# A change to a kernel

A Trainium2 kernel in Tile for eight cores. Each change is traced through the code before it is run; then its result is given, and at the end why.

## The reference

~~~python
import numpy as np
import jax
import jax.numpy as jnp
def _softmax(x, axis=-1):
    return jax.nn.softmax(x, axis=axis)
def _gelu(x):
    return jax.nn.gelu(x, approximate=True)
def _silu(x):
    return jax.nn.silu(x)
def _sigmoid(x):
    return jax.nn.sigmoid(x)
def _layernorm(x, axis=-1, eps=1e-05):
    m = jnp.mean(x, axis=axis, keepdims=True)
    v = jnp.var(x, axis=axis, keepdims=True)
    return (x - m) / jnp.sqrt(v + eps)
def _scatter_add(tgt, idx, src, axis=0):
    return tgt.at[idx].add(src)
def _segment_sum(src, seg, n):
    return jax.ops.segment_sum(src, seg, n)
kernel_name = 'mk_seq_postln_d1_jaxref_r8_5fa99a'
def setup_float32(seed: int=0):
    np.random.seed(seed)
    _w = jnp.asarray
    def _L0_attn_setup():
        import jax, jax.numpy as jnp
        import numpy as np
        from jax import lax
        D_MODEL, D_STATE, D_CONV, EXPAND = (128, 16, 4, 2)
        D_INNER = EXPAND * D_MODEL
        B, L = (2, 256)
        key = jax.random.key(0)
        ks = jax.random.split(key, 8)
        s_in = 1.0 / np.sqrt(D_MODEL)
        s_xp = 1.0 / np.sqrt(D_INNER)
        x = jax.random.normal(ks[0], (B, L, D_MODEL), dtype=jnp.float32)
        W_in = jax.random.uniform(ks[1], (2 * D_INNER, D_MODEL), minval=-s_in, maxval=s_in)
        conv_w = jax.random.uniform(ks[2], (D_INNER, 1, D_CONV), minval=-0.5, maxval=0.5)
        conv_b = jax.random.uniform(ks[3], (D_INNER,), minval=-0.5, maxval=0.5)
        W_xproj = jax.random.uniform(ks[4], (1 + 2 * D_STATE, D_INNER), minval=-s_xp, maxval=s_xp)
        W_dt = jax.random.uniform(ks[5], (D_INNER, 1), minval=-1.0, maxval=1.0)
        b_dt = jax.random.uniform(ks[6], (D_INNER,), minval=-1.0, maxval=1.0)
        A_log = jnp.log(jnp.broadcast_to(jnp.arange(1, D_STATE + 1, dtype=jnp.float32), (D_INNER, D_STATE)))
        D = jnp.ones((D_INNER,), dtype=jnp.float32)
        W_out = jax.random.uniform(ks[7], (D_MODEL, D_INNER), minval=-s_xp, maxval=s_xp)
        return {'x': x, 'W_in': W_in, 'conv_w': conv_w, 'conv_b': conv_b, 'W_xproj': W_xproj, 'W_dt': W_dt, 'b_dt': b_dt, 'A_log': A_log, 'D': D, 'W_out': W_out}
    _L0_attn_in = _L0_attn_setup()
    def _L0_ffn_setup():
        import jax, jax.numpy as jnp
        import numpy as np
        D_MODEL = 128
        HIDDEN = 512
        N_EXPERTS = 8
        TOP_K = 2
        key = jax.random.key(0)
        k_x, k_r, k_w1, k_w2 = jax.random.split(key, 4)
        x = jax.random.normal(k_x, (2, 128, D_MODEL), dtype=jnp.float32)
        Wr = jax.random.normal(k_r, (D_MODEL, N_EXPERTS), dtype=jnp.float32) * 0.02
        W1 = jax.random.normal(k_w1, (N_EXPERTS, D_MODEL, HIDDEN), dtype=jnp.float32) * 0.02
        W2 = jax.random.normal(k_w2, (N_EXPERTS, HIDDEN, D_MODEL), dtype=jnp.float32) * 0.02
        return {'x': x, 'Wr': Wr, 'W1': W1, 'W2': W2}
    _L0_ffn_in = _L0_ffn_setup()
    _d = {'L0_attn_x': _L0_attn_in['x'], 'L0_attn_W_in': _L0_attn_in['W_in'], 'L0_attn_conv_w': _L0_attn_in['conv_w'], 'L0_attn_conv_b': _L0_attn_in['conv_b'], 'L0_attn_W_xproj': _L0_attn_in['W_xproj'], 'L0_attn_W_dt': _L0_attn_in['W_dt'], 'L0_attn_b_dt': _L0_attn_in['b_dt'], 'L0_attn_A_log': _L0_attn_in['A_log'], 'L0_attn_D': _L0_attn_in['D'], 'L0_attn_W_out': _L0_attn_in['W_out'], 'L0_ffn_Wr': _L0_ffn_in['Wr'], 'L0_ffn_W1': _L0_ffn_in['W1'], 'L0_ffn_W2': _L0_ffn_in['W2']}
    _x0 = _d['L0_attn_x']
    _d['L0_attn_x'] = jax.random.normal(jax.random.fold_in(jax.random.key(0), 1), (8, 512, 128), dtype=_x0.dtype)
    del _x0
    return _d
def reference_float32(L0_attn_x, L0_attn_W_in, L0_attn_conv_w, L0_attn_conv_b, L0_attn_W_xproj, L0_attn_W_dt, L0_attn_b_dt, L0_attn_A_log, L0_attn_D, L0_attn_W_out, L0_ffn_Wr, L0_ffn_W1, L0_ffn_W2):
    def _L0_attn_ref(x, W_in, conv_w, conv_b, W_xproj, W_dt, b_dt, A_log, D, W_out):
        import jax, jax.numpy as jnp
        import numpy as np
        from jax import lax
        D_MODEL, D_STATE, D_CONV, EXPAND = (128, 16, 4, 2)
        D_INNER = EXPAND * D_MODEL
        B, L = (2, 256)
        b, l, _ = x.shape
        d_state = A_log.shape[1]
        d_conv = conv_w.shape[-1]
        xz = x @ W_in.T
        x_in, z = jnp.split(xz, 2, axis=-1)
        lhs = jnp.pad(x_in.transpose(0, 2, 1), ((0, 0), (0, 0), (d_conv - 1, 0)))
        conv = lax.conv_general_dilated(lhs, conv_w, window_strides=(1,), padding='VALID', dimension_numbers=('NCW', 'OIW', 'NCW'), feature_group_count=conv_w.shape[0])
        x_conv = jax.nn.silu(conv.transpose(0, 2, 1) + conv_b)
        ssm_in = x_conv @ W_xproj.T
        dt_raw = ssm_in[..., :1]
        B_ssm = ssm_in[..., 1:1 + d_state]
        C_ssm = ssm_in[..., 1 + d_state:]
        delta = jax.nn.softplus(dt_raw @ W_dt.T + b_dt)
        A = -jnp.exp(A_log)
        deltaA = jnp.exp(delta[..., None] * A)
        deltaB_u = delta[..., None] * B_ssm[:, :, None, :] * x_conv[..., None]
        def step(h, inp):
            dA, dBu, c = inp
            h = dA * h + dBu
            y = jnp.einsum('bds,bs->bd', h, c)
            return (h, y)
        h0 = jnp.zeros((b, deltaA.shape[2], d_state), dtype=x.dtype)
        _, ys = lax.scan(step, h0, (deltaA.transpose(1, 0, 2, 3), deltaB_u.transpose(1, 0, 2, 3), C_ssm.transpose(1, 0, 2)))
        y = ys.transpose(1, 0, 2) + x_conv * D
        y = y * jax.nn.silu(z)
        return y @ W_out.T
    def _L0_ffn_ref(x, Wr, W1, W2):
        import jax, jax.numpy as jnp
        import numpy as np
        D_MODEL = 128
        HIDDEN = 512
        N_EXPERTS = 8
        TOP_K = 2
        B, S, D = x.shape
        flat = x.reshape(-1, D)
        logits = flat @ Wr
        top_vals, top_idx = jax.lax.top_k(logits, TOP_K)
        weights = jax.nn.softmax(top_vals, axis=-1)
        top1 = top_idx[:, 0]
        w_top1 = weights[:, 0]
        h = jax.nn.gelu(jnp.einsum('td,edh->teh', flat, W1), approximate=False)
        y = jnp.einsum('teh,ehd->ted', h, W2)
        y_sel = jnp.take_along_axis(y, top1[:, None, None], axis=1)[:, 0, :]
        out = (w_top1[:, None] * y_sel).reshape(B, S, D)
        return out
    x = L0_attn_x
    x = _layernorm(x + _L0_attn_ref(x, L0_attn_W_in, L0_attn_conv_w, L0_attn_conv_b, L0_attn_W_xproj, L0_attn_W_dt, L0_attn_b_dt, L0_attn_A_log, L0_attn_D, L0_attn_W_out), axis=-1)
    x = _layernorm(x + _L0_ffn_ref(x, L0_ffn_Wr, L0_ffn_W1, L0_ffn_W2), axis=-1)
    return x
_drawn_inputs = setup_float32
def setup_float32(seed=0):
    import zlib
    import numpy as np
    out = dict(_drawn_inputs(seed))
    spreads = {'L0_attn_D': (1.0, 0.6)}
    factors = {'L0_attn_W_xproj': 8.0, 'L0_attn_W_dt': 8.0, 'L0_attn_b_dt': 8.0, 'L0_attn_A_log': 8.0}
    for name, (base, spread) in spreads.items():
        noise = np.random.default_rng([zlib.crc32(name.encode()), seed]).standard_normal(out[name].shape)
        drawn = base * np.exp(spread * noise) if base else spread * noise
        out[name] = jnp.asarray(drawn.astype(out[name].dtype))
    for name, factor in factors.items():
        out[name] = (out[name] * factor).astype(out[name].dtype)
    return out
def setup_inputs():
    return {k: jnp.asarray(v).astype(jnp.bfloat16) for k, v in setup_float32(0).items()}
def reference(**inputs):
    out = reference_float32(**{k: v.astype(jnp.float32) for k, v in inputs.items()})
    return jax.tree.map(lambda v: v.astype(jnp.bfloat16), out)
~~~

## The kernel

This version passes the check below. Lines that stand in the diff are not repeated here, as marked.

~~~python
import concourse.bass as bass
from concourse import mybir
BF = mybir.dt.bfloat16
F32 = mybir.dt.float32
U32 = mybir.dt.uint32
Op = mybir.AluOpType
AF = mybir.ActivationFunctionType
P = 128
T = 512
NS = 16
# ... lines 11 to 17 stand in the diff
    first = [(0, 0), (1, 0)]
    for q in range(2, 8):
        first += [(q - 2, 1), (q, 0)]
    first += [(6, 1), (7, 1)]
    return first + [(q, 2) for q in range(8)] + [(q, 3) for q in range(8)]
def kernel(tc, ins, outs):
    nc = tc.nc
    V, S, G, PE, SP = nc.vector, nc.scalar, nc.gpsimd, nc.tensor, nc.sync
    x_in = ins["L0_attn_x"]
    out = outs[0]
    with tc.sbuf_pool(name="const", bufs=1) as cp, tc.sbuf_pool(name="work", bufs=2) as wp, \
            tc.tile_pool(name="dram", bufs=1, space=bass.MemoryType.DRAM) as dp, \
            tc.psum_pool(name="psd", bufs=3) as psd, tc.psum_pool(name="psy", bufs=1) as psy, \
            tc.psum_pool(name="psg", bufs=3) as psg, tc.manual_schedule():
        def gps(name="g"):
            return psg.tile([P, 512], F32, name=name, tag="g")
        def dps(name="d"):
# ... lines 35 to 58 stand in the diff
        V.memset(ones[:], 1.0)
        ident = cp.tile([P, P], BF, name="ident")
        G.affine_select(out=ident[:], in_=ones[:], compare_op=Op.is_equal, fill=0.0, base=0,
                        pattern=[[-1, P]], channel_multiplier=1)
        avg = cp.tile([P, P], BF, name="avg")
        V.memset(avg[:], 1.0 / P)
        iota8 = cp.tile([P, 8], F32, name="iota8")
        G.iota(iota8[:], pattern=[[1, 8]], base=0, channel_multiplier=0, allow_small_or_imprecise_dtypes=True)
        mhalf = cp.tile([P, 1], F32, name="mhalf")
        V.memset(mhalf[:], -0.5)
        xT = cp.tile([P, 3 + T], BF, name="xT")
        V.memset(xT[:, 0:3], 0.0)
        at = {}
        for g in range(4):
# ... lines 73 to 78 stand in the diff
        ps_x = gps("ps_xT")
# ... lines 80 to 129 stand in the diff
        for h in (1, 0):
            PE.matmul(ps_dt[:], wdt[:, h, :], xc[:, h, :], start=(h == 1), stop=(h == 0))
        bt = cp.tile([P, NT, NS], BF, name="bt")
        ps_bt = dps("ps_bt")
        for n in range(NT):
            for h in range(2):
                PE.matmul(ps_bt[:, n * NS:(n + 1) * NS], xc[:, h, n * P:(n + 1) * P], wxT[:, h, 1:17],
                          start=(h == 0), stop=(h == 1))
        V.tensor_copy(bt[:], ps_bt[:, :64].rearrange("p (n s) -> p n s", n=NT))
        ct = cp.tile([NS, T], BF, name="ct")
        ps_ct = dps("ps_ct")
        for h in range(2):
            PE.matmul(ps_ct[:NS, :], wxT[:, h, 17:33], xc[:, h, :], start=(h == 0), stop=(h == 1))
        V.tensor_copy(ct[:], ps_ct[:NS, :])
        c_d = dp.tile([NT, NS, P], BF, name="c_d")
        SP.dma_start(out=c_d[:].rearrange("n s t -> s n t"), in_=ct[:].rearrange("s (n t) -> s n t", n=NT))
        cb = []
        for n in range(NT):
            c = cp.tile([P, NS, P], BF, name=f"cb{n}")
            SP.dma_start(out=c[:], in_=c_d[n].unsqueeze(0).broadcast_to([P, NS, P]))
            cb.append(c)
        w1 = cp.tile([P, 8, 512], BF, name="w1")
        SP.dma_start(out=w1[:], in_=ins["L0_ffn_W1"].rearrange("e d h -> d e h"))
        w2 = cp.tile([P, 8, 4, P], BF, name="w2")
        SP.dma_start(out=w2[:], in_=ins["L0_ffn_W2"].rearrange("e (p c) d -> p e c d", c=4))
        delta = cp.tile([P, 2, T], F32, name="delta")
        dx = cp.tile([P, 2, T], BF, name="dx")
        dxT = cp.tile([P, NT, 2, P], BF, name="dxT")
        for h in range(2):
            S.activation(delta[:, h, :], ps_dt[:], AF.Softplus, bias=bdt[:, h:h + 1], scale=wdf[:, h:h + 1])
        diagB = cp.tile([P, NT, NS, P], BF, name="diagB")
        def diag_b(n, g):
            s0, s1 = 4 * g, 4 * g + 4
# ... lines 163 to 178 stand in the diff
            dv = delta[:, h, :].rearrange("p (n t) -> p n t", n=NT)[:, lo:hi, 1:]
            for s in range(4):
                S.activation(at[h, g][:, lo:hi, s, 1:], dv, AF.Exp, scale=nA[:, h, 4 * g + s:4 * g + s + 1])
        res = cp.tile([P, NT, P], BF, name="res")
        every = [cp.tile([P, 8, P], BF, name=f"every{n}") for n in range(NT)]
        hts = {}
        chs = [None] + [cp.tile([P, 8, 4], BF, name=f"ch{n}") for n in range(1, NT)]
        y02 = psy.tile([P, 2, 2, P], F32, name="y02", tag="y02")
        y13 = psy.tile([P, 2, 2, P], F32, name="y13", tag="y13")
        ys = [y02[:, 0], y13[:, 0], y02[:, 1], y13[:, 1]]
        dD = cp.tile([P, 2, P], BF, name="dD")
        idr = cp.tile([P, P + 8], BF, name="idr")
        woT = cp.tile([P, 2, P + 8], BF, name="woT")
        order = bank_order()
        last = {n: max(i for i, b in enumerate(order) if b[1] == n) for n in range(NT)}
        bg = {}
        def at_step(k, f, *a):
            bg.setdefault(k, []).append((f, a))
        def epi_weights():
            V.tensor_copy(idr[:, :P], ident[:])
            ps = gps("ps_wo")
            wov = wo[:].rearrange("m (d h) -> m h d", h=2)
            PE.matmul(ps[:, 272:280], avg[:], wr[:], start=True, stop=True)
            V.tensor_tensor(idr[:, P:], wr[:], ps[:, 272:280], Op.subtract)
            for h in range(2):
# ... lines 204 to 256 stand in the diff
            for q in range(2):
                px = gps("px")
# ... lines 259 to 269 stand in the diff
            d = st8[n]
            if e == 0:
                d["py"] = gps("py")
# ... lines 273 to 289 stand in the diff
        def a_firsts():
            for h in range(2):
                G.tensor_tensor(a0[:].rearrange("p n (g h) s -> p n h g s", h=2)[:, :, h],
                                delta[:, h, :].rearrange("p (n t) -> p n t", n=NT)[:, :, 0:1].unsqueeze(3).broadcast_to([P, NT, 4, 4]),
                                nA[:, h, :].rearrange("p (g s) -> p g s", g=4).unsqueeze(1).broadcast_to([P, NT, 4, 4]), Op.mult)
            S.activation(a0[:], a0[:], AF.Exp)
# ... lines 296 to 325 stand in the diff
        dbs = {}
        hcs = {}
# ... lines 328 to 333 stand in the diff
            q, n = order[p]
            h, g = q % 2, q // 2
            if g == 0:
                PE.matmul(ys[n][:, h, :], dD[:, h, :], xc[:, h, n * P:(n + 1) * P],
                          start=(h == 0), stop=False)
            for s in range(4):
# ... lines 340 to 379 stand in the diff
~~~

## The check

Each version is built for the chip and then run in the instruction-level simulator with its race detector on. The run must end, and the outputs must be finite and agree with the reference within bounds. A version can fail by a data race, a semaphore race, a deadlock, NaN or inf, wrong values, a read of memory that it has not written, or a refusal by the build. The simulator fills memory that was never written with NaN and refuses most reads of bytes that still belong to an earlier tile. Tile gives a tile its slot at its first write; tiles of one tag take their slots in the order in which the code first writes them, while other ready work may be reordered; a deadlock over slots is found when the kernel is built.

## Change 1, to the kernel above

~~~diff
--- before.py
+++ after.py
@@ -11,7 +11,7 @@
 NT = 4
 EPS = 1e-5
 LAG = 3
-WARM = 20
+WARM = 27
 def input_shard_spec():
     return {"L0_attn_x": (("core_a", "core_b", "hbm"), None, None)}
 def bank_order():
@@ -35,24 +35,24 @@
             return psd.tile([P, 512], F32, name=name, tag="db")
         x_tok = cp.tile([P, NT, P], BF, name="x_tok")
         SP.dma_start(out=x_tok[:], in_=x_in[0].rearrange("(p n) m -> p n m", n=NT))
+        alog = cp.tile([P, 2, NS], BF, name="alog")
+        S.dma_start(out=alog[:], in_=ins["L0_attn_A_log"].rearrange("(p h) s -> p h s", h=2))
+        cw = cp.tile([P, 2, 4], BF, name="cw")
+        SP.dma_start(out=cw[:], in_=ins["L0_attn_conv_w"].rearrange("(p h) o k -> p h (o k)", h=2))
         w_in = cp.tile([P, 2, 2, P], BF, name="w_in")
         S.dma_start(out=w_in[:], in_=ins["L0_attn_W_in"].rearrange("(z p h) m -> p z h m", z=2, h=2))
-        cw = cp.tile([P, 2, 4], BF, name="cw")
-        SP.dma_start(out=cw[:], in_=ins["L0_attn_conv_w"].rearrange("(p h) o k -> p h (o k)", h=2))
         wx = cp.tile([33, 2 * P], BF, name="wx")
-        S.dma_start(out=wx[:], in_=ins["L0_attn_W_xproj"][:, :])
-        alog = cp.tile([P, 2, NS], BF, name="alog")
-        SP.dma_start(out=alog[:], in_=ins["L0_attn_A_log"].rearrange("(p h) s -> p h s", h=2))
+        SP.dma_start(out=wx[:], in_=ins["L0_attn_W_xproj"][:, :])
         cbias = cp.tile([P, 2], BF, name="cbias")
         SP.dma_start(out=cbias[:], in_=ins["L0_attn_conv_b"].rearrange("(p h) -> p h", h=2))
         wdp = cp.tile([P, 2], BF, name="wdp")
         SP.dma_start(out=wdp[:], in_=ins["L0_attn_W_dt"].rearrange("(p h) o -> p (h o)", h=2))
         bdt = cp.tile([P, 2], BF, name="bdt")
         SP.dma_start(out=bdt[:], in_=ins["L0_attn_b_dt"].rearrange("(p h) -> p h", h=2))
+        wo = cp.tile([P, 2 * P], BF, name="wo")
+        SP.dma_start(out=wo[:], in_=ins["L0_attn_W_out"][:, :])
         dpar = cp.tile([P, 2], BF, name="dpar")
         SP.dma_start(out=dpar[:], in_=ins["L0_attn_D"].rearrange("(p h) -> p h", h=2))
-        wo = cp.tile([P, 2 * P], BF, name="wo")
-        SP.dma_start(out=wo[:], in_=ins["L0_attn_W_out"][:, :])
         wr = cp.tile([P, 8], BF, name="wr")
         SP.dma_start(out=wr[:], in_=ins["L0_ffn_Wr"][:, :])
         ones = cp.tile([P, P], BF, name="ones")
@@ -73,6 +73,10 @@
             for h in range(2):
                 at[h, g] = cp.tile([P, NT, 4, P], F32, name=f"a{h}{g}")
                 V.memset(at[h, g][:].rearrange("p n s t -> p (n s) t")[:, :, 0:1], 0.0)
+        nA = cp.tile([P, 2, NS], F32, name="nA")
+        S.activation(nA[:], alog[:], AF.Exp)
+        tiny = cp.tile([P, 1], F32, name="tiny")
+        S.activation(tiny[:], mhalf[:], AF.Silu)
         warm = dps("warm")
         for _ in range(WARM):
             PE.matmul(warm[:, :P], ones[:], ones[:], start=True, stop=True)
@@ -80,50 +84,45 @@
         for n in range(NT):
             PE.matmul(ps_x[:].rearrange("p (t n) -> p n t", n=NT)[:, n, :], x_tok[:, n, :], ident[:],
                       start=True, stop=True)
-        V.tensor_copy(xT[:, 3:259], ps_x[:, :256])
-        S.copy(xT[:, 259:], ps_x[:, 256:])
-        dk = cp.tile([P, 2, 4, P], BF, name="dk")
-        G.affine_select(out=dk[:, 1], in_=cw[:, 1, :].unsqueeze(2).broadcast_to([P, 4, P]),
-                        compare_op=Op.is_equal, fill=0.0, base=0, pattern=[[0, 4], [-1, P]], channel_multiplier=1)
-        V.tensor_tensor(dk[:, 0], ident[:].unsqueeze(1).broadcast_to([P, 4, P]),
-                        cw[:, 0, :].unsqueeze(2).broadcast_to([P, 4, P]), Op.mult)
+        V.tensor_copy(xT[:, 3:], ps_x[:])
         wz = cp.tile([P, 2, P], BF, name="wz")
         ps_w = gps("ps_wz")
         for h in range(2):
             PE.matmul(ps_w[:, h * P:(h + 1) * P], w_in[:, 1, h, :], ident[:], start=True, stop=True)
         S.copy(wz[:], ps_w[:, :256].rearrange("p (h d) -> p h d", h=2))
+        dk = cp.tile([P, 2, 4, P], BF, name="dk")
         wc = cp.tile([P, 2, 4, P], BF, name="wc")
         pw = [gps("ps_wc0"), dps("ps_wc1")]
         for h in (1, 0):
+            G.affine_select(out=dk[:, h], in_=cw[:, h, :].unsqueeze(2).broadcast_to([P, 4, P]),
+                            compare_op=Op.is_equal, fill=0.0, base=0, pattern=[[0, 4], [-1, P]], channel_multiplier=1)
             for k in range(4):
                 PE.matmul(pw[h][:, k * P:(k + 1) * P], w_in[:, 0, h, :], dk[:, h, k, :], start=True, stop=True)
         S.copy(wc[:, 1], pw[1][:].rearrange("p (k d) -> p k d", k=4))
+        V.tensor_scalar(nA[:], nA[:], -1.0, None, Op.mult)
+        wxT = cp.tile([P, 2, 33], BF, name="wxT")
+        wdt = cp.tile([P, 2, P], BF, name="wdt")
+        ps_wx = dps("ps_wx")
+        wxv = wx[:].rearrange("j (d h) -> j h d", h=2)
+        for h in range(2):
+            PE.matmul(ps_wx[:, h * 33:(h + 1) * 33], wxv[:, h, :], ident[:33, :33], start=True, stop=True)
+            PE.matmul(ps_wx[:, 128 + h * P:128 + (h + 1) * P], wxv[0:1, h, :], ones[0:1, :], start=True, stop=True)
         V.tensor_copy(wc[:, 0], pw[0][:].rearrange("p (k d) -> p k d", k=4))
-        nA = cp.tile([P, 2, NS], F32, name="nA")
-        S.activation(nA[:], alog[:], AF.Exp)
+        V.tensor_copy(wdt[:], ps_wx[:, 128:384].rearrange("p (h d) -> p h d", h=2))
+        V.tensor_copy(wxT[:], ps_wx[:, :66].rearrange("p (h d) -> p h d", h=2))
+        wdf = cp.tile([P, 2], F32, name="wdf")
+        V.tensor_copy(wdf[:], wdp[:])
         xc = cp.tile([P, 2, T], BF, name="xc")
         sz = cp.tile([P, 2, T], BF, name="sz")
-        pz = [dps("ps_z0"), dps("ps_z1")]
+        pz = [gps("ps_z0"), gps("ps_z1")]
         for h in range(2):
             PE.matmul(pz[h][:], wz[:, h, :], xT[:, 3:], start=True, stop=True)
-        pc = [gps("ps_cv0"), gps("ps_cv1")]
+        pc = [gps("ps_cv0"), dps("ps_cv1")]
         for h in (1, 0):
             for k in range(4):
                 PE.matmul(pc[h][:], wc[:, h, k, :], xT[:, k:k + T], start=(k == 0), stop=(k == 3))
-        wxT = cp.tile([P, 2, 33], BF, name="wxT")
-        wdt = cp.tile([P, 2, P], BF, name="wdt")
-        ps_wx = gps("ps_wx")
-        wxv = wx[:].rearrange("j (d h) -> j h d", h=2)
-        for h in range(2):
-            PE.matmul(ps_wx[:, h * 33:(h + 1) * 33], wxv[:, h, :], ident[:33, :33], start=True, stop=True)
-            PE.matmul(ps_wx[:, 128 + h * P:128 + (h + 1) * P], wxv[0:1, h, :], ones[0:1, :], start=True, stop=True)
-        V.tensor_copy(wxT[:], ps_wx[:, :66].rearrange("p (h d) -> p h d", h=2))
-        V.tensor_copy(wdt[:], ps_wx[:, 128:384].rearrange("p (h d) -> p h d", h=2))
-        wdf = cp.tile([P, 2], F32, name="wdf")
-        V.tensor_copy(wdf[:], wdp[:])
-        V.tensor_scalar(nA[:], nA[:], -1.0, None, Op.mult)
-        for h in range(2):
-            S.activation(sz[:, h, :], pz[h][:], AF.Silu)
+        S.activation(sz[:, 0, :], pz[0][:], AF.Silu)
+        S.activation(sz[:, 1, :], pz[1][:], AF.Silu)
         for h in (1, 0):
             S.activation(xc[:, h, :], pc[h][:], AF.Silu, bias=cbias[:, h:h + 1])
         ps_dt = gps("ps_dt")
@@ -163,16 +162,15 @@
             G.affine_select(out=diagB[:, n, s0:s1], in_=bt[:, n, s0:s1].unsqueeze(2).broadcast_to([P, 4, P]),
                             compare_op=Op.is_equal, fill=0.0, base=0,
                             pattern=[[0, 4], [-1, P]], channel_multiplier=1)
-        for g in range(2):
-            diag_b(0, g)
-            diag_b(1, g)
-        for n in range(NT):
+        dxps = {}
+        def dx_a(n):
             t0 = n * P
             V.tensor_tensor(dx[:, :, t0:t0 + P], delta[:, :, t0:t0 + P], xc[:, :, t0:t0 + P], Op.mult)
-            ps = (gps if n % 2 else dps)("ps_dxT")
+            ps = dxps[n] = gps("ps_dxT")
             for h in range(2):
                 PE.matmul(ps[:, h * P:(h + 1) * P], dx[:, h, t0:t0 + P], ident[:], start=True, stop=True)
-            V.tensor_copy(dxT[:, n], ps[:, :256].rearrange("p (h d) -> p h d", h=2))
+        def dx_b(n):
+            V.tensor_copy(dxT[:, n], dxps[n][:, :256].rearrange("p (h d) -> p h d", h=2))
         a0 = cp.tile([P, NT, 8, 4], F32, name="a0")
         def exps(q, lo, hi):
             h, g = q % 2, q // 2
@@ -204,53 +202,57 @@
                 PE.matmul(ps[:, h * 136:h * 136 + P], wov[:, h, :], ident[:], start=True, stop=True)
                 PE.matmul(ps[:, h * 136 + P:(h + 1) * 136], wov[:, h, :], idr[:, P:], start=True, stop=True)
             V.tensor_copy(woT[:], ps[:, :272].rearrange("p (h d) -> p h d", h=2))
-        def rstd(src):
-            st = wp.tile([P, 6], F32, name="st", tag="st")
-            V.bn_stats(st[:], src)
-            mv = wp.tile([P, 2], F32, name="mv", tag="mv", bufs=4)
-            V.bn_aggr(mv[:], st[:])
-            ve = wp.tile([P, 1], F32, name="ve", tag="ve")
+        st8 = [dict() for _ in range(NT)]
+        def small(d, key, cols=1, dt=F32):
+            t = d[key] = wp.tile([P, cols], dt, name=key, tag=key, bufs=3)
+            return t
+        def var_rs(d, k, st):
+            mv = small(d, "mv" + k, 2)
+            V.bn_aggr(mv[:], st)
+            ve = small(d, "ve" + k)
             V.tensor_scalar(ve[:], mv[:, 1:2], EPS, None, Op.add)
-            rs = wp.tile([P, 1], F32, name="rs", tag="rs", bufs=4)
+            rs = small(d, "rs" + k)
             G.tensor_tensor(rs[:], ve[:], mhalf[:], Op.pow)
-            return mv, rs
-        st8 = [dict() for _ in range(NT)]
-        def e_gate(n):
+        def neg_bias(d, k):
+            nb = small(d, "nb" + k)
+            V.tensor_scalar(nb[:], d["mv" + k][:, 0:1], d["rs" + k][:], -1.0, Op.mult, Op.mult)
+        def e_gate(n, copy=True):
             d = st8[n]
             t0 = n * P
             yg = wp.tile([P, 2, P], BF, name="yg", tag="yg")
+            r1 = gps("r1")
+            PE.matmul(r1[:, :136], xT[:, 3 + t0:3 + t0 + P], idr[:], start=True, stop=False)
             V.tensor_tensor(yg[:], ys[n], sz[:, :, t0:t0 + P], Op.mult)
-            r1 = d["r1"] = gps("r1")
-            PE.matmul(r1[:, :136], xT[:, 3 + t0:3 + t0 + P], idr[:], start=True, stop=False)
             for h in range(2):
                 PE.matmul(r1[:, :136], yg[:, h, :], woT[:, h, :], start=False, stop=(h == 1))
-        def e_stats(n):
-            d = st8[n]
-            r1 = d["r1"]
-            lg = wp.tile([P, 8], F32, name="lg", tag="lg")
-            V.tensor_copy(lg[:], r1[:, P:136])
-            d["ln"] = rstd(r1[:, :P])
-            m8 = d["m8"] = wp.tile([P, 8], F32, name="m8", tag="m8")
-            V.max(m8[:], lg[:])
-            i8 = wp.tile([P, 8], U32, name="i8", tag="i8")
-            V.max_index(i8[:], m8[:], lg[:])
-            i0 = wp.tile([P, 1], F32, name="i0", tag="i0")
-            V.tensor_copy(i0[:], i8[:, 0:1])
-            oh = wp.tile([P, 8], BF, name="oh", tag="oh")
-            V.tensor_scalar(oh[:], iota8[:], i0[:], None, Op.is_equal)
+            d["rt"] = r1
+            if copy:
+                rt = small(d, "rt", 136)
+                S.copy(rt[:], r1[:, :136])
+        def e_s1(n):
+            d = st8[n]
+            st = small(d, "st", 6)
+            V.bn_stats(st[:], d["rt"][:, :P])
+            V.max(small(d, "m8", 8)[:], d["rt"][:, P:136])
+        def e_s2(n):
+            d = st8[n]
+            V.max_index(small(d, "i8", 8, U32)[:], d["m8"][:], d["rt"][:, P:136])
+            var_rs(d, "a", d["st"][:])
+        def e_s3(n):
+            d = st8[n]
+            V.tensor_copy(small(d, "i0")[:], d["i8"][:, 0:1])
+            V.tensor_scalar(small(d, "oh", 8, BF)[:], iota8[:], d["i0"][:], None, Op.is_equal)
             dm = d["dm"] = wp.tile([P, 8, P], BF, name="dm", tag="dm")
-            G.affine_select(out=dm[:], in_=oh[:].unsqueeze(2).broadcast_to([P, 8, P]),
+            G.affine_select(out=dm[:], in_=d["oh"][:].unsqueeze(2).broadcast_to([P, 8, P]),
                             compare_op=Op.is_equal, fill=0.0, base=0,
                             pattern=[[0, 8], [-1, P]], channel_multiplier=1)
         def e_norm(n):
             d = st8[n]
-            mv, rs = d["ln"]
+            neg_bias(d, "a")
             x1 = d["x1"] = wp.tile([P, P], BF, name="x1", tag="x1", bufs=3)
-            V.tensor_scalar(x1[:], d["r1"][:, :P], mv[:, 0:1], rs[:], Op.subtract, Op.mult)
-            df = wp.tile([P, 1], F32, name="df", tag="df")
-            V.tensor_scalar(df[:], d["m8"][:, 0:1], d["m8"][:, 1:2], rs[:], Op.subtract, Op.mult)
-            th = d["th"] = wp.tile([P, 1], F32, name="th", tag="th", bufs=3)
-            S.activation(th[:], df[:], AF.Tanh, scale=0.5)
+            S.activation(x1[:], d["rt"][:, :P], AF.Identity, bias=d["nba"][:], scale=d["rsa"][:])
+            V.tensor_scalar(small(d, "df")[:], d["m8"][:, 0:1], d["m8"][:, 1:2], d["rsa"][:], Op.subtract, Op.mult)
+            S.activation(small(d, "th")[:], d["df"][:], AF.Tanh, scale=0.5)
         def e_disp(n):
             d = st8[n]
             xm = d["xm"] = wp.tile([P, 8, P], BF, name="xm", tag="xm")
@@ -259,11 +261,14 @@
                 PE.matmul(px[:], d["x1"][:], d["dm"][:, 4 * q:4 * q + 4, :], start=True, stop=True)
                 S.copy(xm[:, 4 * q:4 * q + 4, :], px[:].rearrange("p (e t) -> p e t", e=4))
             d["ha"] = wp.tile([P, 32, P], BF, name="ha", tag="ha")
-        def e_up(n, e):
-            d = st8[n]
-            ph = gps("ph")
+        def e_up(n, e, ph=None, rhs=None):
+            d = st8[n]
+            if ph is None:
+                ph = gps("ph")
+            if rhs is None:
+                rhs = d["xm"][:, e, :]
             for c in range(4):
-                PE.matmul(ph[:, c * P:(c + 1) * P], w1[:, e].rearrange("p (j c) -> p c j", c=4)[:, c], d["xm"][:, e, :],
+                PE.matmul(ph[:, c * P:(c + 1) * P], w1[:, e].rearrange("p (j c) -> p c j", c=4)[:, c], rhs,
                           start=True, stop=True)
             S.activation(d["ha"][:, 4 * e:4 * e + 4, :], ph[:].rearrange("p (k t) -> p k t", k=4), AF.Gelu)
         def e_down(n, e):
@@ -273,17 +278,24 @@
             for c in range(4):
                 PE.matmul(d["py"][:, :P], d["ha"][:, 4 * e + c, :], w2[:, e, c, :],
                           start=(e == 0 and c == 0), stop=(e == 7 and c == 3))
+        def e_wt(n):
+            d = st8[n]
+            V.tensor_scalar(small(d, "wt")[:], d["th"][:], 0.5, 0.5, Op.mult, Op.add)
+        def e_r2(n):
+            d = st8[n]
+            r2 = d["r2"] = wp.tile([P, P], F32, name="r2", tag="r2")
+            V.scalar_tensor_tensor(r2[:], d["py"][:, :P], d["wt"][:], d["x1"][:], Op.mult, Op.add)
+        def e_r2s(n):
+            d = st8[n]
+            V.bn_stats(small(d, "sr", 6)[:], d["r2"][:])
+        def e_r2v(n):
+            d = st8[n]
+            var_rs(d, "b", d["sr"][:])
         def e_res(n):
             d = st8[n]
-            wt = wp.tile([P, 1], F32, name="wt", tag="wt")
-            V.tensor_scalar(wt[:], d["th"][:], 0.5, 0.5, Op.mult, Op.add)
-            r2 = d["r2"] = wp.tile([P, P], F32, name="r2", tag="r2")
-            V.scalar_tensor_tensor(r2[:], d["py"][:, :P], wt[:], d["x1"][:], Op.mult, Op.add)
-            d["ln2"] = rstd(r2[:])
+            neg_bias(d, "b")
+            S.activation(res[:, n, :], d["r2"][:], AF.Identity, bias=d["nbb"][:], scale=d["rsb"][:])
         def e_out(n):
-            d = st8[n]
-            mv, rs = d["ln2"]
-            V.tensor_scalar(res[:, n, :], d["r2"][:], mv[:, 0:1], rs[:], Op.subtract, Op.mult)
             cc.remote_dma_broadcast_einops(every[n][:], res[:, n], remote_sem=cc.sems[n], repeat="R p f -> S p R f")
             cc.wait_inc(cc.sems[n], 16, acquire=[every[n][:]])
             SP.dma_start(out=out[:, n * P:(n + 1) * P, :].rearrange("r p f -> p r f"), in_=every[n][:])
@@ -296,30 +308,43 @@
         def carry_batch(n, lo, hi):
             G.tensor_tensor(chs[n][:, lo:hi].unsqueeze(3), hts[n - 1][:, lo:hi, :, P - 1:P],
                             a0[:, n, lo:hi].unsqueeze(3), Op.mult)
-        exps(0, 0, 1)
-        at_step(0, exps, 0, 1, NT)
-        at_step(0, a_firsts)
         for q in range(1, 8):
             at_step(max(0, 2 * q - 3), exps, q, 0, NT)
         for i, (n, g) in enumerate([(0, 2), (1, 2), (0, 3), (1, 3)]):
             at_step(i, diag_b, n, g)
         for g in range(4):
             at_step(8 + 2 * g, diag_b, 2, g)
-            at_step(16 + 2 * g, diag_b, 3, g)
-        at_step(3, epi_weights)
-        epi = {n: last[n] + LAG + 1 for n in range(NT)}
-        mm0 = {0: 21, 1: 25, 2: 30, 3: 39}
-        for n in range(NT):
-            k = epi[n]
-            at_step(k, e_gate, n)
-            at_step(k + 1, e_stats, n)
-            at_step(k + 2, e_norm, n)
-            at_step(max(k + 3, mm0[n] - 1), e_disp, n)
-            for e in range(8):
-                at_step(mm0[n] + e // 2, e_up, n, e)
-                at_step(mm0[n] + e // 2 + 1, e_down, n, e)
-            at_step(mm0[n] + 6, e_res, n)
-            at_step(mm0[n] + 7, e_out, n)
+            at_step(14 + 2 * g, diag_b, 3, g)
+        for n in (2, 3):
+            at_step(n, dx_a, n)
+            at_step(n + 2, dx_b, n)
+        plan = {0: dict(gate=17, s1=18, s2=19, s3=19, norm=20, disp=21, up=21),
+                1: dict(gate=19, s1=20, s2=21, s3=21, norm=22, disp=24, up=25),
+                2: dict(gate=27, s1=28, s2=28, s3=28, norm=29, disp=30, up=30)}
+        for n, pl in plan.items():
+            at_step(pl["gate"], e_gate, n)
+            at_step(pl["s1"], e_s1, n)
+            at_step(pl["s2"], e_s2, n)
+            at_step(pl["s3"], e_s3, n)
+            at_step(pl["norm"], e_norm, n)
+            at_step(pl["disp"], e_disp, n)
+            u = pl["up"]
+            if n < 2:
+                at_step(u, e_wt, n)
+                for e in range(8):
+                    at_step(u + e // 2, e_up, n, e)
+                    at_step(u + e // 2 + 1, e_down, n, e)
+                at_step(u + 6, e_r2, n)
+                at_step(u + 6, e_r2s, n)
+                at_step(u + 7, e_r2v, n)
+                at_step(u + 8, e_res, n)
+                at_step(u + 9, e_out, n)
+            else:
+                at_step(u, e_wt, n)
+                for e in range(2):
+                    at_step(u, e_up, n, e)
+                    at_step(u + 1, e_up, n, e + 2)
+                    at_step(u + 1, e_down, n, e)
         for n in (2, 3):
             at_step(last[n - 1] - 3, carry_batch, n, 0, 4)
             at_step(last[n - 1] + 1, carry_batch, n, 4, 8)
@@ -328,6 +353,8 @@
         def db_main(p):
             q, n = order[p]
             db = dbs[p] = psd.tile([P, 4, P], F32, name="db", tag="db")
+            if 3 <= p < 18:
+                PE.matmul(db[:, 0:2], ident[:], diagB[:, 0, 0:2, :], start=True, stop=True)
             PE.matmul(db[:], dxT[:, n, q % 2, :], diagB[:, n, 4 * (q // 2):4 * (q // 2) + 4, :],
                       start=True, stop=(n == 0))
         def sigma(p):
@@ -340,40 +367,110 @@
                 PE.matmul(ys[n][:, h, :], ident[:], hcs[p][:, s, :], start=False, stop=(q == 7 and s == 3))
         def hcmul(p, eng):
             q, n = order[p]
-            hc = hcs[p] = wp.tile([P, 4, P], BF, name="hc", tag="hc", bufs=7)
+            hc = hcs[p] = wp.tile([P, 4, P], BF, name="hc", tag="hc", bufs=6)
             eng.tensor_tensor(hc[:], hts[n][:, q], cb[n][:, 4 * (q // 2):4 * (q // 2) + 4, :], Op.mult)
-        on_v = {p for p in range(32) if p % 4 == 2} | {31}
+        def scan(p):
+            q, n = order[p]
+            h, g = q % 2, q // 2
+            if n not in hts:
+                hts[n] = wp.tile([P, 8, 4, P], BF, name=f"ht{n}", tag="ht", bufs=3)
+            V.tensor_tensor_scan(hts[n][:, q].rearrange("p s t -> p (s t)"),
+                                 at[h, g][:, n].rearrange("p s t -> p (s t)"),
+                                 dbs[p][:].rearrange("p s t -> p (s t)"), 0.0, Op.mult, Op.add)
+        def carry(p):
+            q, n = order[p]
+            if n == 1:
+                V.tensor_tensor(chs[1][:, q].unsqueeze(2), hts[0][:, q, :, P - 1:P],
+                                a0[:, 1, q].unsqueeze(2), Op.mult)
+            if n:
+                PE.matmul(dbs[p][:, :, 0:1], ident[:], chs[n][:, q].unsqueeze(2), start=False, stop=True)
+        on_v = {p for p in range(30) if p % 4 == 2} | {30, 31}
+        diag_b(0, 0)
+        dx_a(0)
+        diag_b(1, 0)
+        dx_b(0)
+        exps(0, 0, 1)
+        dx_a(1)
+        exps(0, 1, NT)
+        diag_b(0, 1)
+        diag_b(1, 1)
+        dx_b(1)
+        a_firsts()
+        for h in range(2):
+            V.tensor_scalar(dD[:, h, :], ident[:], dpar[:, h:h + 1], None, Op.mult)
         with tc.collective(replica_groups=[list(range(8))], shared_outs=[e[:] for e in every], sems=NT) as cc:
-            for h in range(2):
-                V.tensor_scalar(dD[:, h, :], ident[:], dpar[:, h:h + 1], None, Op.mult)
-            for p in range(3):
-                db_main(p)
-            n_steps = 32 + LAG + 30
-            for p in range(n_steps):
-                if 0 <= p - LAG < 32:
+            db_main(0)
+            db_main(1)
+            epi_weights()
+            for p in range(32):
+                if p + 1 < 32:
+                    carry(p + 1)
+                if p + 2 < 32:
+                    db_main(p + 2)
+                if p >= LAG:
                     sigma(p - LAG)
                 for f, a in bg.get(p, ()):
                     f(*a)
-                if p + 1 < 32:
-                    q1, n1 = order[p + 1]
-                    if n1:
-                        if n1 == 1:
-                            V.tensor_tensor(chs[1][:, q1].unsqueeze(2), hts[0][:, q1, :, P - 1:P],
-                                            a0[:, 1, q1].unsqueeze(2), Op.mult)
-                        PE.matmul(dbs[p + 1][:, :, 0:1], ident[:], chs[n1][:, q1].unsqueeze(2), start=False, stop=True)
-                if p < 32:
-                    q, n = order[p]
-                    h, g = q % 2, q // 2
-                    if n not in hts:
-                        hts[n] = wp.tile([P, 8, 4, P], BF, name=f"ht{n}", tag="ht", bufs=3)
-                    V.tensor_tensor_scan(hts[n][:, q].rearrange("p s t -> p (s t)"),
-                                         at[h, g][:, n].rearrange("p s t -> p (s t)"),
-                                         dbs[p][:].rearrange("p s t -> p (s t)"), 0.0, Op.mult, Op.add)
-                    if p not in on_v:
-                        hcmul(p, G)
-                if p - 1 in on_v and p < 32:
+                scan(p)
+                if p not in on_v:
+                    hcmul(p, G)
+                if p - 1 in on_v:
                     hcmul(p - 1, V)
-                if p == 31:
-                    hcmul(31, V)
-                if p + 3 < 32:
-                    db_main(p + 3)
+            hcmul(31, V)
+            d = st8[3]
+            d2 = st8[2]
+            sigma(29)
+            e_up(2, 4)
+            e_down(2, 2)
+            sigma(30)
+            e_up(2, 5)
+            e_down(2, 3)
+            sigma(31)
+            e_gate(3, copy=False)
+            e_up(2, 6)
+            e_down(2, 4)
+            e_up(2, 7)
+            e_down(2, 5)
+            e_s1(3)
+            e_s2(3)
+            V.tensor_copy(small(d, "i0")[:], d["i8"][:, 0:1])
+            V.tensor_scalar(small(d, "oh", 8, F32)[:], iota8[:], d["i0"][:], None, Op.is_equal)
+            x1 = d["x1"] = wp.tile([P, P], BF, name="x1", tag="x1", bufs=3)
+            V.tensor_scalar(x1[:], d["rt"][:, :P], d["mva"][:, 0:1], d["rsa"][:], Op.subtract, Op.mult)
+            pt = dps("pt")
+            PE.matmul(pt[:, :P], x1[:], ident[:], start=True, stop=True)
+            x1T = wp.tile([P, P], BF, name="x1T", tag="x1T", bufs=1)
+            V.tensor_copy(x1T[:], pt[:, :P])
+            V.tensor_scalar(small(d, "df")[:], d["m8"][:, 0:1], d["m8"][:, 1:2], d["rsa"][:], Op.subtract, Op.mult)
+            S.activation(small(d, "th")[:], d["df"][:], AF.Tanh, scale=0.5)
+            d["ha"] = wp.tile([P, 32, P], BF, name="ha", tag="ha")
+            e_up(3, 0, dps("ph"), x1T[:])
+            e_up(3, 1, dps("ph"), x1T[:])
+            e_down(2, 6)
+            e_down(2, 7)
+            e_up(3, 2, dps("ph"), x1T[:])
+            e_r2(2)
+            e_r2s(2)
+            e_r2v(2)
+            e_wt(3)
+            V.tensor_scalar(small(d, "ow", 8)[:], d["oh"][:], d["wt"][:], None, Op.mult)
+            V.tensor_scalar(res[:, 2, :], d2["r2"][:], d2["mvb"][:, 0:1], d2["rsb"][:], Op.subtract, Op.mult)
+            e_out(2)
+            acc = x1
+            pe = None
+            for e in range(8):
+                if e + 3 < 8:
+                    e_up(3, e + 3, dps("ph"), x1T[:])
+                if e % 4 == 0:
+                    pe = gps("pe")
+                for c in range(4):
+                    PE.matmul(pe[:, (e % 4) * P:(e % 4 + 1) * P], d["ha"][:, 4 * e + c, :], w2[:, e, c, :],
+                              start=(c == 0), stop=(c == 3))
+                nacc = wp.tile([P, P], F32, name="acc", tag="acc")
+                V.scalar_tensor_tensor(nacc[:], pe[:, (e % 4) * P:(e % 4 + 1) * P], d["ow"][:, e:e + 1], acc[:],
+                                       Op.mult, Op.add)
+                acc = nacc
+            V.bn_stats(small(d, "sr", 6)[:], acc[:])
+            var_rs(d, "b", d["sr"][:])
+            V.tensor_scalar(res[:, 3, :], acc[:], d["mvb"][:, 0:1], d["rsb"][:], Op.subtract, Op.mult)
+            e_out(3)
~~~

### Trace

1. The diff, hunk by hunk.
- `WARM` goes from 20 to 27.
- DMA loads are reordered: `alog` goes to the S queue, `wx` to SP.
- `nA`'s Exp moves up, and `tiny` is added.
- `xT` is evacuated in one V copy; both halves of `dk` come from G; `ps_wx` becomes a `dps` tile, `pz` become `gps`, and `ps_cv1` becomes `dps`.
- `dx_a`/`dx_b` replace the dx loop, with `ps_dxT` on tag "g".
- Epilogue: `small` (bufs=3 per key), `var_rs`, `neg_bias`, `e_s1..e_s3`, `e_wt`, `e_r2`, `e_r2s`, `e_r2v`, `e_res`, `e_out`.
- Schedule: the `plan` dict for n=0..2 replaces `mm0` and `epi`.
- `db_main` gains a matmul that is then overwritten, for 3 <= p < 18.
- The driver: `scan`, `carry`, `for p in range(32)`, then a hand-written tail for n=2 and n=3. `hc` bufs goes from 7 to 6.

2. Setup reads. `S.activation(nA[:], alog[:], AF.Exp)` follows alog's DMA, and `V.tensor_scalar(nA[:], nA[:], -1.0, ...)` still precedes `exps` and `a_firsts`. `tiny` reads `mhalf`, which `V.memset(mhalf[:], -0.5)` wrote. `dk[:, h]` is filled by G inside the loop just before the matmuls that read it. Each new name has its writer first.

3. Setup slots. Tag "db" receives warm, ps_wc1, ps_wx, ps_cv1, ps_bt, ps_ct, db0, db1 in three slots. ps_cv1 follows warm's matmuls; ps_bt follows `S.copy(wc[:, 1], ...)`; ps_ct follows the wdt and wxT copies. Tag "g" receives ps_x, ps_wz, ps_wc0, pz0, pz1, pc0, ps_dt, dxT0, dxT1, and then ps_wo. pz0 follows the xT copy, pz1 the wz copy, pc0 the wc0 copy, and ps_dt `S.activation(sz[:, 0, :], ...)`. Every acquisition has its release written earlier, so no cycle forms.

4. Do db tiles exceed three? At step p, `db_main(p + 2)` is written while p and p+1 are live; p-1 was consumed by `scan(p - 1)`. That makes three tiles. The added matmul writes `db[:, 0:2]` with start=True, then the main one, also start=True, covers the whole tile. The Trainium skill's PSUM page says a start clears the bits and overwrites, and its TensorE page that MATMULs complete in program order. The values are those of the main matmul.

5. Carries. The order is (0,0),(1,0),(0,1),(2,0),...,(6,1),(7,1), then n=2 at 16..23 and n=3 at 24..31. First trip: carry(2) at p=1 reads `hts[0][:, 0]`, scanned at 0. Middle: carry(16) at p=15 reads the `chs[2]` low half, written by `carry_batch` at 12; its newest input, (3,1), was scanned at 8. Last: carry(31) at p=30 uses the `chs[3]` high half from step 24, after scan(23). All are ordered by data.

6. Are diagonals ready in time? diag_b(2,0) is at step 8 and db_main(16) at 14; diag_b(3,3) is at 20 and db_main(30) at 28. dx_b(2) is at 4 and dx_b(3) at 5, both before 14. Ready.

7. y banks. n=2 starts at sigma(16), step 19, clearing y02's bits; n=0 finished with sigma(13) at step 16 and is gated at 17. n=3 starts at step 27; n=1 finished at 18 and is gated at 19. The clear touches bits only, not finished sums.

8. hc with six slots. `sigma(p - LAG)` follows hcmul by three steps, and V's entries come one step late. About four are live, below six.

9. Tag "g" in the epilogue. py0 is live from step 22 to `e_r2(0)` at 27, and py1 starts at 26, leaving one slot for ph, which each Gelu frees. py1 ends at `e_r2(1)` in step 31, inserted before `e_down(2, 0)` of step 31. In the tail, py2 and r1 of n=3 leave one slot for ph6 and ph7. Progress is possible.

10. Does every scheduled step run? The driver is `for p in range(32)`, calling `bg.get(p, ())`, so keys 0 to 31 run. The old driver was `n_steps = 32 + LAG + 30`, or 65 steps. Take n=0, u=21: r2 at 27, r2v at 28, res at 29, out at 30; all run. Take n=1, u=25: the last e_down falls at 25+3+1=29; `e_r2` and `e_r2s` at 31; `at_step(u + 7, e_r2v, n)` at 32; `e_res` at 33; `e_out` at 34. Keys 32, 33 and 34 are never reached by the loop.

11. Does the tail supply them? After `hcmul(31, V)` it calls `e_r2(2)`, `e_r2s(2)`, `e_r2v(2)`, writes `res[:, 2, :]`, calls `e_out(2)`, and ends with `res[:, 3, :]` and `e_out(3)`. No `e_r2v(1)`, `e_res(1)`, `e_out(1)` appears, and nothing drains `bg` again. The driver hunk is printed to its end.

12. Consequence. `res[:, 1, :]` is never written, the broadcast into `every[1]` is never issued, and the only store to columns 128..255 of `out`, `SP.dma_start(out=out[:, n * P:(n + 1) * P, :]...)` with n=1, never exists. Those output bytes stay unwritten, and the simulator fills unwritten memory with NaN. No later instruction depends on them, so the missing work causes no stall. `shared_outs` lists `every[1]`, and `cc.sems[1]` stays unused; whether the collective's builder objects is not visible in the printed lines.

13. The rest of the tail. x1T is x1 transposed by the identity; `pe` gives [t, d]; `ow = oh * wt` selects the expert; acc starts from x1. That matches the reference. `small(d, "oh", 8, F32)` shares a tag with the BF tiles, and a tag's slots take the largest. ha(3) takes ha(1)'s slot, whose last read was step 29. This tail is sound.

14. Forecast. The slots, the carries and the n=3 path close. The fault certain on every schedule is the dropped end of block n=1: a quarter of the output is never stored and should read as NaN. A builder complaint about the unused shared output is a lesser possibility.

Verdict before the run: it produces NaN or inf (chance of passing: 4 in 100).

### Result

The version gave wrong values.

~~~text
AssertionError: relative error 5.000152e-01 > 2e-2
assert 0.5000152160117459 < 0.02
~~~

## Why change 1 failed

Another version passed the same check. Against the failing version:

~~~diff
--- before.py
+++ after.py
@@ -204,7 +204,7 @@
             V.tensor_copy(woT[:], ps[:, :272].rearrange("p (h d) -> p h d", h=2))
         st8 = [dict() for _ in range(NT)]
         def small(d, key, cols=1, dt=F32):
-            t = d[key] = wp.tile([P, cols], dt, name=key, tag=key, bufs=3)
+            t = d[key] = wp.tile([P, cols], dt, name=key, tag=key, bufs=2 if cols > 8 else 3)
             return t
         def var_rs(d, k, st):
             mv = small(d, "mv" + k, 2)
@@ -420,6 +420,7 @@
             d = st8[3]
             d2 = st8[2]
             sigma(29)
+            e_r2v(1)
             e_up(2, 4)
             e_down(2, 2)
             sigma(30)
@@ -427,6 +428,8 @@
             e_down(2, 3)
             sigma(31)
             e_gate(3, copy=False)
+            e_res(1)
+            e_out(1)
             e_up(2, 6)
             e_down(2, 4)
             e_up(2, 7)
@@ -434,7 +437,7 @@
             e_s1(3)
             e_s2(3)
             V.tensor_copy(small(d, "i0")[:], d["i8"][:, 0:1])
-            V.tensor_scalar(small(d, "oh", 8, F32)[:], iota8[:], d["i0"][:], None, Op.is_equal)
+            V.tensor_scalar(small(d, "ohf", 8, F32)[:], iota8[:], d["i0"][:], None, Op.is_equal)
             x1 = d["x1"] = wp.tile([P, P], BF, name="x1", tag="x1", bufs=3)
             V.tensor_scalar(x1[:], d["rt"][:, :P], d["mva"][:, 0:1], d["rsa"][:], Op.subtract, Op.mult)
             pt = dps("pt")
@@ -453,7 +456,7 @@
             e_r2s(2)
             e_r2v(2)
             e_wt(3)
-            V.tensor_scalar(small(d, "ow", 8)[:], d["oh"][:], d["wt"][:], None, Op.mult)
+            V.tensor_scalar(small(d, "ow", 8)[:], d["ohf"][:], d["wt"][:], None, Op.mult)
             V.tensor_scalar(res[:, 2, :], d2["r2"][:], d2["mvb"][:, 0:1], d2["rsb"][:], Op.subtract, Op.mult)
             e_out(2)
             acc = x1
~~~

The deciding rule comes from the code: `at_step` only appends to `bg`, and an entry runs only if the driver reaches its key. The driver was `n_steps = 32 + LAG + 30`, or 65 steps; it is now `for p in range(32)`, ending at key 31.

For n=1, `up=25` puts `e_r2v` at 32, `e_res` at 33 and `e_out` at 34. None is emitted, and the tail finishes only blocks 2 and 3. So `res[:, 1, :]` is never written, and the broadcast and the store of positions 128..255 on the second axis of `out` never exist.

`e_out(1)` also holds that block's `cc.wait_inc`. An announced count is waited for at kernel end, but this one was never announced, so nothing hangs.

The message fits the arithmetic. Layernorm gives every row almost the same norm, so reading one block of four as zeros gives sqrt(1/4) = 0.5. The remainder, 0.5000152² − 0.25 ≈ 1.52e-5, is an error of about 0.0039 of the whole norm in the other blocks. The norm-ratio metric is likely, not printed.

The repair calls `e_r2v(1)` after `sigma(29)`, and `e_res(1)` and `e_out(1)` after `e_gate(3, copy=False)`. That cures the fault by restoring the missing work. The other lines of the diff give wide `small` tiles two slots and rename one tag; neither could supply a missing quarter of the output. A chip would be harmed too: the program holds no instruction that stores that block.

The trace in hindsight. Steps 10 and 11 found the true cause and their counts hold: 32, 33 and 34 lie outside `range(32)`. The forecast went wrong in step 12, with "Those output bytes stay unwritten, and the simulator fills unwritten memory with NaN", which step 14 carried into the forecast.

It was assumed that the NaN fill covers the external `out` tensor. No instruction of the kernel reads the missing block, since the `res[:, 1, :]` readers are gone with `e_out(1)`. So no NaN could enter on the way, and the class hung only on what the untouched output buffer holds.

The stated check says unwritten memory is NaN; the finite 0.5000152 shows that this output did not read so, and zeros match. The printed code fixed the missing quarter, but not that starting content.

Step 13 called `small(d, "oh", 8, F32)` sound beside the BF tiles of that tag; no run isolates this. The repair renames that tile to `ohf`, but the missing quarter alone accounts for nearly all of the printed error.

To carry over. When a deferred-work table's driver loop is shortened, list the largest key of each block and match every key past the new end with an explicit call in the tail. Where a final store is missing, decide separately whether anything in the kernel reads the missing data before forecasting NaN over finite wrong values.
